# A change to a kernel

A Trainium2 kernel in Tile for eight cores. Each change is traced through the code before it is run; then its result is given, and at the end why.

## The inputs

From the reference program:

~~~python
kernel_name = 'mk_xattn_ffn_d1_seqx_r4_e00080'
~~~

The reference program's inputs, by name, type and shape, before any split over the cores:

~~~text
x: bfloat16 [16, 256, 512]
ctx_2048: bfloat16 [16, 256, 512]
L0_xattn_ssm_kernel: bfloat16 [32, 512]
L0_xattn_D: bfloat16 [32]
L0_ffn_gate_w: bfloat16 [512, 8]
L0_ffn_w_gate: bfloat16 [8, 512, 352]
L0_ffn_w_up: bfloat16 [8, 512, 352]
L0_ffn_w_down: bfloat16 [8, 352, 512]
L0_ffn_sw_gate: bfloat16 [512, 704]
L0_ffn_sw_up: bfloat16 [512, 704]
L0_ffn_sw_down: bfloat16 [704, 512]
~~~

## The kernel

This version passes the check below.

~~~python
import concourse.bass as bass
import concourse.tile as tile
from concourse import mybir
from concourse.libnrt import PhysicalAddress, get_dma_mask_from_physical, logical_to_physical_core_id
from concourse.masks import make_identity
BF = mybir.dt.bfloat16
F32 = mybir.dt.float32
I32 = mybir.dt.int32
U32 = mybir.dt.uint32
ACT = mybir.ActivationFunctionType
OP = mybir.AluOpType
AX = mybir.AxisListType
ET = mybir.EngineType
AXES = ("core_a", "core_b", "hbm")
EPS = 1e-5
def input_shard_spec():
    return {
        "x": (None, AXES, None),
        "ctx_2048": (None, AXES, None),
        "L0_xattn_ssm_kernel": (AXES, None),
        "L0_xattn_D": (AXES,),
    }
def with_ap(ap, dims, extra=0):
    return bass.AP(ap.tensor, ap.offset + extra, [list(ap.ap[0])] + [list(d) for d in dims])
def kernel(tc, ins, outs):
    nc = tc.nc
    x, ctx = ins["x"], ins["ctx_2048"]
    kern, Dv = ins["L0_xattn_ssm_kernel"], ins["L0_xattn_D"]
    gw = ins["L0_ffn_gate_w"]
    wg, wu, wd = ins["L0_ffn_w_gate"], ins["L0_ffn_w_up"], ins["L0_ffn_w_down"]
    sg, su, sd = ins["L0_ffn_sw_gate"], ins["L0_ffn_sw_up"], ins["L0_ffn_sw_down"]
    out = outs[0]
    import contextlib
    with contextlib.ExitStack() as es:
        P = es.enter_context(tc.sbuf_pool(name="persist", bufs=1))
        W = es.enter_context(tc.sbuf_pool(name="weights", bufs=1))
        dram = es.enter_context(tc.tile_pool(name="dram", bufs=1, space=bass.MemoryType.DRAM))
        C = 104
        xt = [P.tile([128, 512], BF, name=f"xt{h}") for h in range(4)]
        ct = [P.tile([128, 512], BF, name=f"ct{h}") for h in range(4)]
        kpad = dram.tile([4, 640], BF, name="kpad")
        zt = P.tile([4, 128], BF, name="zt")
        nc.vector.memset(zt[:], 0.0)
        zw = P.tile([128, 128], BF, name="zw")
        nc.vector.memset(zw[:], 0.0)
        H = P.tile([128, 4, 512], BF, name="H")
        dcol = P.tile([128, 4], BF, name="dcol")
        def load(eng, dst, src, h):
            eng.dma_start(out=dst[h][:], in_=src[:, h * 8:(h + 1) * 8, :].rearrange("b j l -> j b l"))
        nc.sync.dma_start(out=kpad[:, 128:640], in_=kern[:, :])
        nc.scalar.dma_start(out=kpad[:, 0:128], in_=zt[:])
        load(nc.sync, ct, ctx, 0)
        nc.sync.dma_start(out=dcol[:], in_=bass.AP(Dv[:].tensor, Dv[:].offset, [[0, 128], [1, 4]]))
        k0 = kpad[0:1, 128:640]
        load(nc.sync, xt, x, 0)
        load(nc.sync, ct, ctx, 1)
        mhalf = P.tile([128, 1], F32, name="mhalf")
        nc.vector.memset(mhalf[:], -0.5)
        warm = P.tile([128, 1], F32, name="warm")
        nc.scalar.activation(out=warm[:], in_=mhalf[:], func=ACT.Silu)
        nc.scalar.dma_start(out=H[:, 0, :], in_=bass.AP(k0.tensor, k0.offset - 127, [[1, 128], [1, 512]]))
        nc.scalar.dma_start(out=H[:, 1:4, :], in_=bass.AP(k0.tensor, k0.offset + 640 - 127, [[1, 128], [640, 3], [1, 512]]))
        load(nc.sync, xt, x, 1)
        for h in (2, 3):
            load(nc.sync, ct, ctx, h)
            load(nc.sync, xt, x, h)
        ident = P.tile([128, 128], BF, name="ident")
        make_identity(nc, ident[:])
        anti = P.tile([128, 128], BF, name="anti")
        nc.gpsimd.memset(anti[:], 0.0)
        nc.gpsimd.affine_select(out=anti[:], in_=anti[:], pattern=[[1, 128]], compare_op=OP.not_equal,
                                fill=1.0, base=-127, channel_multiplier=1)
        dcolf = P.tile([128, 4], F32, name="dcolf")
        nc.vector.tensor_copy(dcolf[:], dcol[:])
        dd = P.tile([128, 4, 128], BF, name="dd")
        def mkdd(h):
            (nc.gpsimd if h >= 2 else nc.vector).tensor_scalar(out=dd[:, h, :], in0=ident[:], scalar1=dcolf[:, h:h + 1], scalar2=None, op0=OP.mult)
        Yd = [dram.tile([512, 512], BF, name=f"Yd{g}") for g in range(2)]
        xnD = dram.tile([256, 512], BF, name="xnD")
        gws = W.tile([128, 4, 8], BF, name="gws")
        nc.sync.dma_start(out=gws[:], in_=gw[:, :].rearrange("(k p) e -> p k e", p=128))
        sgw = W.tile([128, 4, 704], BF, name="sgw")
        suw = W.tile([128, 4, 704], BF, name="suw")
        sdw = W.tile([128, 6, 512], BF, name="sdw")
        nc.sync.dma_start(out=sgw[:], in_=sg[:, :].rearrange("(k p) f -> p k f", p=128))
        nc.sync.dma_start(out=suw[:], in_=su[:, :].rearrange("(k p) f -> p k f", p=128))
        nc.sync.dma_start(out=sdw[:, 0:5, :], in_=sd[0:640, :].rearrange("(k p) f -> p k f", p=128))
        nc.sync.dma_start(out=sdw[0:64, 5, :], in_=sd[640:704, :])
        wgs, wus, wds, wdt = [], [], [], []
        WG = W.tile([128, 8, 4, 352], BF, name="WG")
        WU = W.tile([128, 8, 4, 352], BF, name="WU")
        WD = W.tile([128, 8, 3, 512], BF, name="WD")
        for e in range(8):
            nc.sync.dma_start(out=WG[:, e], in_=wg[e].rearrange("(k p) f -> p k f", p=128))
            nc.sync.dma_start(out=WU[:, e], in_=wu[e].rearrange("(k p) f -> p k f", p=128))
            nc.sync.dma_start(out=WD[:, e, 0:2, :], in_=wd[e][0:256, :].rearrange("(k p) f -> p k f", p=128))
            nc.sync.dma_start(out=WD[32:128, e, 2, :], in_=wd[e][256:352, :])
            wgs.append(WG[:, e]); wus.append(WU[:, e]); wds.append(WD[:, e])
        for g in range(2):
            nc.sync.dma_start(out=Yd[g][:, :].rearrange("(p a) f -> p (a f)", p=128), in_=with_ap(zw[:], [[0, 16], [1, 128]]))
        iotaf = P.tile([128, 256], F32, name="iotaf")
        nc.gpsimd.iota(iotaf[:], pattern=[[1, 256]], base=0, channel_multiplier=0, allow_small_or_imprecise_dtypes=True)
        iota0 = P.tile([128, 256], BF, name="iota0")
        iota1 = P.tile([128, C], BF, name="iota1")
        pcol = P.tile([128, 1], F32, name="pcol")
        nc.gpsimd.iota(pcol[:], pattern=[[0, 1]], base=0, channel_multiplier=1, allow_small_or_imprecise_dtypes=True)
        ones = P.tile([128, 128], BF, name="ones")
        nc.vector.memset(ones[:], 1.0)
        tri = P.tile([128, 128], BF, name="tri")
        nc.gpsimd.affine_select(out=tri[:], in_=ones[:], pattern=[[1, 128]], compare_op=OP.is_gt,
                                fill=0.0, base=0, channel_multiplier=-1)
        io8 = P.tile([128, 2, 8], F32, name="io8")
        nc.gpsimd.iota(io8[:], pattern=[[0, 2], [1, 8]], base=0, channel_multiplier=0, allow_small_or_imprecise_dtypes=True)
        ebase = P.tile([128, 2, 8], F32, name="ebase")
        nc.vector.memset(ebase[:], 2.718281828459045)
        Rm = []
        for g in range(2):
            r = P.tile([128, 2, 8, 6], BF, name=f"Rm{g}")
            nc.vector.memset(r[:, :, :, 3:4], 1.0)
            for h in range(2):
                nc.vector.memset(r[:, h, :, 1:2], 128.0 * h)
            Rm.append(r)
        stat = P.tile([128, 8, 6], F32, name="stat")
        mv = P.tile([128, 8, 2], F32, name="mv")
        ve = P.tile([128, 8, 1], F32, name="ve")
        rstd = P.tile([128, 8, 1], F32, name="rstd")
        nmr = P.tile([128, 8, 1], F32, name="nmr")
        def ln_a(i, src):
            nc.vector.bn_stats(out=stat[:, i, :], in_=src)
            nc.vector.bn_aggr(out=mv[:, i, :], in_=stat[:, i, :])
            nc.vector.tensor_scalar(out=ve[:, i, :], in0=mv[:, i, 1:2], scalar1=EPS, scalar2=None, op0=OP.add)
            nc.gpsimd.tensor_tensor(out=rstd[:, i, :], in0=ve[:, i, :], in1=mhalf[:], op=OP.pow)
        def ln_b(i, src, dst):
            nc.vector.tensor_scalar(out=dst, in0=src, scalar1=mv[:, i, 0:1], scalar2=rstd[:, i, :],
                                    op0=OP.subtract, op1=OP.mult)
        x2 = [P.tile([128, 512], F32, name=f"x2_{h}") for h in range(4)]
        xn = [P.tile([128, 512], BF, name=f"xn{h}") for h in range(4)]
        xnT = [P.tile([128, 4, 256], BF, name=f"xnT{g}") for g in range(2)]
        fin = [P.tile([128, 512], BF, name=f"fin{h}") for h in range(4)]
        comb = [P.tile([128, 2, 8], F32, name=f"comb{g}") for g in range(2)]
        combo = [P.tile([128, 2, 8], F32, name=f"combo{g}") for g in range(2)]
        posm = [P.tile([128, 2, 8], F32, name=f"posm{g}") for g in range(2)]
        flag = P.tile([128, 2], F32, name="flag")
        flagi = P.tile([128, 1], I32, name="flagi")
        ps = es.enter_context(tc.psum_pool(name="ps", bufs=6))
        pacc = es.enter_context(tc.psum_pool(name="pacc", bufs=2))
        F = es.enter_context(tc.sbuf_pool(name="ffn", bufs=2))
        aes = contextlib.ExitStack()
        A = aes.enter_context(tc.sbuf_pool(name="att", bufs=2))
        def hi6(m):
            return 64 if m == 5 else 128
        def bank(name="bank"):
            return ps.tile([128, 512], F32, name="bank", tag="bank")
        def bankT():
            return ps.tile([128, 1024], BF, name="bankT", tag="bank")
        G = [P.tile([128, 512], BF, name=f"G{h}") for h in range(4)]
        kTs, qTs, kvs, Ys = {}, {}, {}, {}
        def toep(h):
            gp = bank()
            nc.tensor.matmul(gp[:, 0:128], lhsT=ident[:], rhs=dd[:, h, :], start=True, stop=False)
            nc.tensor.matmul(gp[:, 0:128], lhsT=anti[:], rhs=H[:, h, 0:128], start=False, stop=True)
            nc.tensor.matmul(gp[:, 128:512], lhsT=anti[:], rhs=H[:, h, 128:512], start=True, stop=True)
            if h == 0:
                nc.scalar.copy(out=G[h][:, 0:128], in_=gp[:, 0:128])
                nc.scalar.copy(out=G[h][:, 128:512], in_=gp[:, 128:512])
            else:
                nc.scalar.copy(out=G[h][:], in_=gp[:])
        def wrapT(src, dst, dve=False):
            tp = bankT()[:, 0:512].rearrange("p (l a b) -> p l a b", l=4, a=8)
            for l in range(4):
                nc.tensor.transpose(tp[:, l].rearrange("p a b -> p (a b)"), src[:, l * 128:(l + 1) * 128], ident[:])
            if dve:
                nc.vector.tensor_copy(dst[:, :, 0:8, :], tp)
            else:
                nc.scalar.copy(out=dst[:, :, 0:8, :], in_=tp)
        def wr(dst):
            nc.vector.tensor_copy(dst[:, :, 8:12, :], dst[:, :, 0:4, :])
        qn = {}
        def tk(h):
            kTs[h] = A.tile([128, 4, 12, 16], BF, name="kT", bufs=3)
            wrapT(ct[h][:], kTs[h], dve=(h == 0))
        def qa(h):
            ln_a(h, xt[h][:])
        def qb(h):
            qn[h] = A.tile([128, 512], BF, name="q")
            ln_b(h, xt[h][:], qn[h][:])
        def tq(h):
            qTs[h] = A.tile([128, 4, 12, 16], BF, name="qT", bufs=3)
            wrapT(qn[h][:], qTs[h])
        def kvf(h, parts=1):
            kv = kvs[h] = A.tile([128, 4, 5, 128], BF, name="kv", bufs=3)
            kb = kTs[h][:]
            n = 4 // parts
            for i in range(parts):
                nc.vector.tensor_tensor(
                    out=kv[:, i * n:(i + 1) * n], in0=with_ap(kb, [[192, n], [0, 5], [1, 128]], extra=i * n * 192),
                    in1=with_ap(kb, [[192, n], [16, 5], [1, 128]], extra=i * n * 192), op=OP.mult)
        Bs = {}
        def conv(h, lts, later=None, last=3):
            kv = kvs[h]
            if lts[0] == 0:
                Ys[h] = A.tile([128, 4, 5, 128], BF, name="Y")
                Bs[h] = bank()
            Y = Ys[h]
            Bv = Bs[h][:].rearrange("p (l f) -> p l f", l=4)
            for lt in lts:
                Aps = bank()
                for mt in range(lt + 1):
                    d = lt - mt
                    lw = G[h][:, d * 128:(d + 1) * 128]
                    nc.tensor.matmul(Aps[:], lhsT=lw, rhs=kv[:, mt, 0:4, :], start=(mt == 0), stop=(mt == lt))
                    nc.tensor.matmul(Bv[:, lt, 0:64], lhsT=lw, rhs=kv[:, mt, 4, 0:64], start=(mt == 0), stop=(mt == lt))
                cp = [(Y[:, lt, 0:4, :].rearrange("p a b -> p (a b)"), Aps[:])]
                if lt == last:
                    cp.append((Y[:, :, 4, 0:64], Bv[:, :, 0:64]))
                for (dst, src) in cp:
                    if later is None:
                        nc.scalar.copy(out=dst, in_=src)
                    else:
                        later.append((dst, src))
        Zs, Os = {}, {}
        def zA(h):
            qT, Y = qTs[h], Ys[h]
            Zp = A.tile([128, 4, 5, 128], BF, name="Zp")
            nc.vector.tensor_tensor(out=Zp[:, :, 0:4, :], in0=with_ap(qT[:], [[192, 4], [16, 4], [1, 128]]), in1=Y[:, :, 0:4, :], op=OP.mult)
            nc.vector.tensor_tensor(out=Zp[:, :, 4, :].rearrange("p l (r f) -> p l r f", r=2),
                                    in0=with_ap(qT[:], [[192, 4], [64, 2], [1, 64]], extra=64),
                                    in1=with_ap(Y[:], [[640, 4], [0, 2], [1, 64]], extra=512), op=OP.mult)
            Zs[h] = [Zp, None]
        def zB(h):
            qT, Y = qTs[h], Ys[h]
            Zn = A.tile([128, 4, 3, 8, 16], BF, name="Zn")
            Yv = Y[:].rearrange("p l d (j b) -> p l d j b", b=16)
            for d in (1, 2, 3):
                nc.vector.tensor_tensor(out=Zn[:, :, d - 1, d:8, :], in0=qT[:, :, 0:8 - d, :], in1=Yv[:, :, d, 0:8 - d, :], op=OP.mult)
                nc.vector.tensor_tensor(out=Zn[:, :, d - 1, 0:d, :], in0=qT[:, :, 8 - d:8, :], in1=Yv[:, :, d, 8 - d:8, :], op=OP.mult)
            Zs[h][1] = Zn
        def o(h):
            Zp, Zn = Zs[h]
            O = Os[h] = pacc.tile([128, 512], F32, name="acc") if h < 3 else bank()
            for lt in range(4):
                if h < 2:
                    nc.tensor.matmul(O[:, lt * 128:(lt + 1) * 128], lhsT=ident[:], rhs=xt[h][:, lt * 128:(lt + 1) * 128], start=True, stop=False)
                for e in range(8):
                    lw = Zp[:, lt, e, :] if e < 5 else Zn[:, lt, e - 5].rearrange("p a b -> p (a b)")
                    nc.tensor.matmul(O[:, lt * 128:(lt + 1) * 128], lhsT=lw, rhs=ident[:], start=(e == 0 and h >= 2), stop=(e == 7))
        def fx(h):
            i = 4 + h
            if h >= 2:
                nc.vector.tensor_tensor(out=x2[h][:], in0=Os[h][:], in1=xt[h][:], op=OP.add)
            ln_a(i, (x2 if h >= 2 else Os)[h][:])
            nc.gpsimd.tensor_scalar(out=nmr[:, i, :], in0=rstd[:, i, :], scalar1=mv[:, i, 0:1], scalar2=-1.0, op0=OP.mult, op1=OP.mult)
        def xnf(h):
            i = 4 + h
            nc.scalar.activation(out=xn[h][:], in_=(x2 if h >= 2 else Os)[h][:], func=ACT.Identity, scale=rstd[:, i, :], bias=nmr[:, i, :])
        def xT(h):
            tp = bankT()[:, 0:512].rearrange("p (l a) -> p l a", l=4)
            for l in range(4):
                nc.tensor.transpose(tp[:, l], xn[h][:, l * 128:(l + 1) * 128], ident[:])
            nc.scalar.copy(out=xnT[h // 2][:, :, (h % 2) * 128:(h % 2 + 1) * 128], in_=tp)
        idw = {}
        ixs = {}
        idg = P.tile([128, 8, 1], I32, name="idg")
        p4096 = P.tile([128, 1], F32, name="p4096")
        Ss = {}
        R = [dict() for _ in range(2)]
        def logits(g):
            rp = R[g]["rp"] = bank()
            lg = rp[:, 0:16].rearrange("p (h e) -> p h e", h=2)
            for h in range(2):
                for k in range(4):
                    nc.tensor.matmul(lg[:, h, :], lhsT=xnT[g][:, k, h * 128:(h + 1) * 128], rhs=gws[:, k, :], start=(k == 0), stop=(k == 3))
        def rtop(g):
            lg = R[g]["rp"][:, 0:16].rearrange("p (h e) -> p h e", h=2)
            ls = F.tile([128, 2, 8], F32, name="ls")
            nc.vector.tensor_copy(ls[:], lg)
            mx = R[g]["mx"] = F.tile([128, 2, 8], F32, name="mx")
            mi = F.tile([128, 2, 8], U32, name="mi")
            for h in range(2):
                nc.vector.max(out=mx[:, h, :], in_=ls[:, h, :])
            ex = R[g]["ex"] = F.tile([128, 2, 8], F32, name="ex")
            nc.vector.tensor_tensor(out=ex[:], in0=mx[:], in1=mx[:, :, 0:1].to_broadcast([128, 2, 8]), op=OP.subtract)
            nc.gpsimd.tensor_tensor(out=ex[:], in0=ebase[:], in1=ex[:], op=OP.pow)
            for h in range(2):
                nc.vector.max_index(mi[:, h, :], mx[:, h, :], ls[:, h, :])
            mif = F.tile([128, 2, 2], F32, name="mif")
            nc.vector.tensor_copy(mif[:], mi[:, :, 0:2])
            ohs = R[g]["ohs"] = []
            for k in range(2):
                oh = F.tile([128, 2, 8], F32, name=f"oh{k}")
                nc.vector.tensor_tensor(out=oh[:], in0=io8[:], in1=mif[:, :, k:k + 1].to_broadcast([128, 2, 8]), op=OP.is_equal)
                ohs.append(oh)
            M = R[g]["M"] = F.tile([128, 2, 8], BF, name="M")
            nc.vector.tensor_tensor(out=M[:], in0=ohs[0][:], in1=ohs[1][:], op=OP.add)
        def ranks(g):
            rp, M = R[g]["rp"], R[g]["M"]
            rk = rp[:, 32:48].rearrange("p (h e) -> p h e", h=2)
            nc.tensor.matmul(rk[:, 0, :], lhsT=tri[:], rhs=M[:, 0, :], start=True, stop=True)
            nc.tensor.matmul(rk[:, 1, :], lhsT=ones[:], rhs=M[:, 0, :], start=True, stop=False)
            nc.tensor.matmul(rk[:, 1, :], lhsT=tri[:], rhs=M[:, 1, :], start=False, stop=True)
            nc.tensor.matmul(rp[:, 64:72], lhsT=ones[:], rhs=M[:, 0, :], start=True, stop=False)
            nc.tensor.matmul(rp[:, 64:72], lhsT=ones[:], rhs=M[:, 1, :], start=False, stop=True)
            nc.vector.scalar_tensor_tensor(out=posm[g][:], in0=rk, scalar=1.0, in1=M[:], op0=OP.add, op1=OP.mult)
            nc.vector.tensor_reduce(out=flag[:, g:g + 1], in_=rp[:, 64:72], op=OP.max, axis=AX.X)
            Ss[g] = F.tile([128, 2, 8, C], BF, name="S")
        def selS(g, e):
            eng = nc.gpsimd if (g == 0 and e >= 4) or (g == 1 and e == 0) else nc.vector
            for h in range(2):
                eng.tensor_scalar(out=Ss[g][:, h, e, :], in0=iota1[:], scalar1=posm[g][:, h, e:e + 1], scalar2=None, op0=OP.is_equal)
        def soft(g):
            ex, ohs = R[g]["ex"], R[g]["ohs"]
            sm = F.tile([128, 2, 1], F32, name="sm")
            nc.vector.tensor_reduce(out=sm[:], in_=ex[:], op=OP.add, axis=AX.X)
            nc.vector.reciprocal(sm[:], sm[:])
            wk = F.tile([128, 2, 2], F32, name="wk")
            nc.vector.tensor_tensor(out=wk[:], in0=ex[:, :, 0:2], in1=sm[:].to_broadcast([128, 2, 2]), op=OP.mult)
            t0 = F.tile([128, 2, 8], F32, name="t0")
            nc.vector.tensor_tensor(out=comb[g][:], in0=ohs[0][:], in1=wk[:, :, 0:1].to_broadcast([128, 2, 8]), op=OP.mult)
            nc.vector.tensor_tensor(out=t0[:], in0=ohs[1][:], in1=wk[:, :, 1:2].to_broadcast([128, 2, 8]), op=OP.mult)
            nc.vector.tensor_tensor(out=comb[g][:], in0=comb[g][:], in1=t0[:], op=OP.add)
            c4 = comb[g][:].rearrange("p h (e o) -> p h e o", o=1)
            nc.vector.tensor_copy(Rm[g][:, :, :, 2:3], ohs[1][:].rearrange("p h (e o) -> p h e o", o=1))
            nc.vector.tensor_copy(Rm[g][:, :, :, 4:5], c4)
            nc.vector.tensor_tensor(out=Rm[g][:, :, :, 5:6], in0=c4, in1=Rm[g][:, :, :, 4:5], op=OP.subtract)
            nc.vector.scalar_tensor_tensor(out=combo[g][:], in0=posm[g][:], scalar=float(C), in1=comb[g][:], op0=OP.is_gt, op1=OP.mult)
        def ids(g, es_=(0, 8)):
            lo, hi = es_
            ip = bank()
            for e in range(lo, hi):
                for h in range(2):
                    nc.tensor.matmul(ip[0:C, e * 6:e * 6 + 6], lhsT=Ss[g][:, h, e, :], rhs=Rm[g][:, h, e, :], start=(h == 0), stop=(h == 1))
            if lo == 0:
                idw[g] = F.tile([128, 8, 3], F32, name="idw")
                ixs[g] = F.tile([128, 8, 1], I32, name="ixs")
            iw = idw[g][0:C, lo:hi, :]
            nc.vector.tensor_reduce(out=iw, in_=ip[0:C, lo * 6:hi * 6].rearrange("p (e a b) -> p e a b", e=hi - lo, a=3), op=OP.add, axis=AX.X)
            t = F.tile([128, 8, 1], F32, name="ixt")[0:C, lo:hi, :]
            nc.vector.tensor_scalar(out=t, in0=iw[:, :, 1:2], scalar1=0.5, scalar2=p4096[0:C, :], op0=OP.is_lt, op1=OP.mult)
            nc.vector.scalar_tensor_tensor(out=t, in0=iw[:, :, 0:1], scalar=2.0, in1=t, op0=OP.mult, op1=OP.add)
            if g == 1:
                nc.vector.tensor_copy(idg[0:C], iw[:, :, 0:1])
            nc.vector.scalar_tensor_tensor(out=ixs[g][0:C, lo:hi, :], in0=iw[:, :, 1:2], scalar=-1.0, in1=t, op0=OP.add, op1=OP.add)
        acc = {}
        shT = {}
        sgs = {}
        sgu = W.tile([128, 4, 128], BF, name="sgu")
        def mksgu():
            nc.gpsimd.tensor_copy(sgu[:, :, 64:128], sgw[:, :, 640:704])
            nc.gpsimd.tensor_copy(sgu[:, :, 0:64], suw[:, :, 640:704])
        def sgp(g, m):
            if m == 0:
                shT[g] = F.tile([128, 6, 256], BF, name="shT", bufs=2)
            o = m * 128
            p = bank()
            if m == 5:
                for k in range(4):
                    nc.tensor.matmul(p[:, 0:256], lhsT=sgu[:, k, :], rhs=xnT[g][:, k, :], start=(k == 0), stop=(k == 3))
                sl = F.tile([128, 256], BF, name="sl", bufs=3)
                nc.scalar.activation(out=sl[0:64], in_=p[64:128, 0:256], func=ACT.Silu)
                sgs[g, m] = (p, sl)
                return
            for k in range(4):
                nc.tensor.matmul(p[:, 0:256], lhsT=sgw[:, k, o:o + 128], rhs=xnT[g][:, k, :], start=(k == 0), stop=(k == 3))
            for k in range(4):
                nc.tensor.matmul(p[:, 256:512], lhsT=suw[:, k, o:o + 128], rhs=xnT[g][:, k, :], start=(k == 0), stop=(k == 3))
            sl = F.tile([128, 256], BF, name="sl", bufs=3)
            nc.scalar.activation(out=sl[:], in_=p[:, 0:256], func=ACT.Silu)
            sgs[g, m] = (p, sl)
        def sgh(g, m, h):
            if h == 0:
                if m == 0:
                    shT[g] = F.tile([128, 6, 256], BF, name="shT", bufs=2)
                sgs[g, m] = (bank(), F.tile([128, 256], BF, name="sl", bufs=3))
            p, sl = sgs[g, m]
            o, c = m * 128, h * 128
            for (w, q) in ((sgw, 0), (suw, 256)):
                for k in range(4):
                    nc.tensor.matmul(p[:, q + c:q + c + 128], lhsT=w[:, k, o:o + 128], rhs=xnT[g][:, k, c:c + 128], start=(k == 0), stop=(k == 3))
            if h == 1:
                nc.scalar.activation(out=sl[:], in_=p[:, 0:256], func=ACT.Silu)
        def sgq(g, m, h):
            p, o, c = bank(), m * 128, h * 128
            for (w, q) in ((sgw, 0), (suw, 128)):
                for k in range(4):
                    nc.tensor.matmul(p[:, q:q + 128], lhsT=w[:, k, o:o + 128], rhs=xnT[g][:, k, c:c + 128], start=(k == 0), stop=(k == 3))
            sl = F.tile([128, 256], BF, name="sl", bufs=3)
            nc.scalar.activation(out=sl[:, 0:128], in_=p[:, 0:128], func=ACT.Silu)
            sgs[g, m, h] = (p, sl)
        def sgqm(g, m, h):
            p, sl = sgs[g, m, h]
            nc.vector.tensor_tensor(out=shT[g][:, m, h * 128:(h + 1) * 128], in0=p[:, 128:256], in1=sl[:, 0:128], op=OP.mult)
        def sgm(g, m):
            p, sl = sgs[g, m]
            if m == 5:
                nc.vector.tensor_tensor(out=shT[g][0:64, m, :], in0=p[0:64, 0:256], in1=sl[0:64], op=OP.mult)
                return
            nc.vector.tensor_tensor(out=shT[g][:, m, :], in0=p[:, 256:512], in1=sl[:], op=OP.mult)
        def sd_(g, ts, ms=(0, 1, 2, 3, 4, 5)):
            for t in ts:
                if ms[0] == 0:
                    acc[g, t] = pacc.tile([128, 512], F32, name="acc")
                a = acc[g, t]
                for m in ms:
                    nc.tensor.matmul(a[:], lhsT=shT[g][0:hi6(m), m, t * 128:(t + 1) * 128], rhs=sdw[0:hi6(m), m, :], start=(m == 0), stop=(g == 0 and m == 5))
        ND = (8, 3)
        xgT, hTs, ys, STs = {}, {}, {}, {}
        xss = {}
        def gather(e):
            xs = xss[e] = RP[0].tile([128, 512], BF, name="xs", bufs=5)
            nc.gpsimd.indirect_dma_start(out=xs[0:C, :], out_offset=None, in_=xnD[:, :],
                                         in_offset=bass.IndirectOffsetOnAxis(ap=idg[0:C, e, :], axis=0), bounds_check=255, oob_is_err=False)
        def disp(g, e):
            if g == 1:
                tp = bankT()[:, 0:4 * C].rearrange("p (k c) -> p k c", k=4)
                for k in range(4):
                    nc.tensor.transpose(tp[:, k, :], xss[e][0:C, k * 128:(k + 1) * 128], ident[0:C, 0:C])
                xg = xgT[g, e] = F.tile([128, 4, C], BF, name="xg", bufs=3)
                nc.vector.tensor_copy(xg[:], tp)
                return
            p = bank()
            pv = p[:, 0:4 * C].rearrange("p (k c) -> p k c", k=4)
            for k in range(4):
                for h in range(2):
                    nc.tensor.matmul(pv[:, k, :], lhsT=xn[2 * g + h][:, k * 128:(k + 1) * 128], rhs=Ss[g][:, h, e, :], start=(h == 0), stop=(h == 1))
            xg = xgT[g, e] = F.tile([128, 4, C], BF, name="xg", bufs=3)
            if g == 0 and e >= 2:
                nc.scalar.copy(out=xg[:], in_=pv)
            else:
                nc.vector.tensor_copy(xg[:], pv)
        def selT(g, e):
            if e < ND[g]:
                return
            ST = STs[g, e] = RP[0].tile([128, 256], BF, name=f"ST{g}", bufs=8 - ND[g])
            nc.vector.tensor_scalar(out=ST[0:C], in0=iota0[0:C], scalar1=idw[g][0:C, e, 0:1], scalar2=None, op0=OP.is_equal)
        def gateup(g, e):
            pg, pu = bank(), bank()
            for (p, w) in ((pg, wgs[e]), (pu, wus[e])):
                for m in range(3):
                    o = m * 128 if m < 2 else 224
                    for k in range(4):
                        nc.tensor.matmul(p[:, m * C:(m + 1) * C], lhsT=w[:, k, o:o + 128], rhs=xgT[g, e][:, k, :], start=(k == 0), stop=(k == 3))
            sl = F.tile([128, 3 * C], BF, name="slr")
            nc.scalar.activation(out=sl[:], in_=pg[:, 0:3 * C], func=ACT.Silu)
            hT = hTs[g, e] = F.tile([128, 3, C], BF, name="hTr", bufs=3)
            nc.vector.tensor_tensor(out=hT[:].rearrange("p m c -> p (m c)"), in0=pu[:, 0:3 * C], in1=sl[:], op=OP.mult)
        def down(g, e):
            p = bank()
            for m in range(3):
                nc.tensor.matmul(p[0:C, :], lhsT=hTs[g, e][:, m, :], rhs=wds[e][:, m, :], start=(m == 0), stop=(m == 2))
            y = ys[g, e] = (RP[0].tile([128, 512], BF, name="y1", bufs=8 - ND[g]) if e >= ND[g] else F.tile([128, 512], BF, name="y0", bufs=4))
            nc.scalar.activation(out=y[0:C], in_=p[0:C, :], func=ACT.Copy, scale=idw[g][0:C, e, 2:3])
            if e < ND[g]:
                nc.gpsimd.indirect_dma_start(out=Yd[g][:, :], out_offset=bass.IndirectOffsetOnAxis(ap=ixs[g][0:C, e, :], axis=0),
                                             in_=y[0:C, :], in_offset=None, bounds_check=511, oob_is_err=False)
        Yl = {}
        def yload(g, eng):
            for t in range(2):
                Yl[g, t] = RP[0].tile([128, 2, 512], BF, name="Yl", bufs=3)
                eng.dma_start(out=Yl[g, t][:], in_=Yd[g][t * 256:(t + 1) * 256, :].rearrange("(p k) f -> p k f", k=2))
        def yadd(g, ts=(0, 1)):
            for t in ts:
                h = 2 * g + t
                nc.vector.tensor_tensor(out=x2[h][:], in0=x2[h][:], in1=Yl[g, t][:, 0, :], op=OP.add)
                nc.vector.tensor_tensor(out=(fin if g == 0 else x2)[h][:], in0=x2[h][:], in1=Yl[g, t][:, 1, :], op=OP.add)
        def x2acc(t):
            nc.vector.tensor_tensor(out=x2[t][:], in0=acc[0, t][:], in1=x2[t][:], op=OP.add)
        def x2cp(t):
            nc.scalar.copy(out=x2[t][:], in_=Os[t][:])
        def combine(g, e, ts=(0, 1)):
            if e < ND[g]:
                return
            for t in ts:
                nc.tensor.matmul(acc[g, t][:], lhsT=STs[g, e][0:C, t * 128:(t + 1) * 128], rhs=ys[g, e][0:C, :], start=False, stop=(e == 7))
        def final(g, ts=(0, 1)):
            for t in ts:
                h = 2 * g + t
                nc.vector.tensor_tensor(out=fin[h][:], in0=acc[g, t][:], in1=x2[h][:], op=OP.add)
        def consts():
            nc.vector.tensor_copy(iota0[:], iotaf[:])
            nc.vector.tensor_scalar(out=p4096[:], in0=pcol[:], scalar1=4096.0, scalar2=None, op0=OP.add)
            nc.vector.tensor_scalar(out=iota1[:], in0=iotaf[:, 0:C], scalar1=1.0, scalar2=None, op0=OP.add)
            for g in range(2):
                nc.vector.tensor_copy(Rm[g][:, :, :, 0:1].rearrange("p a b c -> p (a b c)"), pcol[:].to_broadcast([128, 16]))
        RP = []
        def step(g, i, extra=None, extra2=None):
            if i + 2 < 8: disp(g, i + 2)
            if i + 1 < 8: gateup(g, i + 1)
            if i + 1 < 8: selT(g, i + 1)
            if extra: extra()
            if i < 8: down(g, i)
            if extra2: extra2()
            if i >= 1: combine(g, i - 1, (0,))
        mg = tc.manual_schedule(engines={ET.PE, ET.DVE, ET.Activation, ET.Pool})
        mg.__enter__()
        mkdd(0)
        junk = pacc.tile([128, 512], F32, name="acc")
        def heat(n):
            for _ in range(n):
                nc.tensor.matmul(junk[:], lhsT=zw[:], rhs=with_ap(zw[:], [[0, 4], [1, 128]]), start=True, stop=True)
        heat(7)
        tk(0); heat(3); wr(kTs[0]); kvf(0, 4); toep(0); mkdd(1); tk(1); heat(1); wr(kTs[1]); qa(0); kvf(1); mkdd(2); mkdd(3); qb(0); qa(1)
        for c in range(4):
            nc.gpsimd.memset(WD[0:32, 2 * c:2 * c + 2, 2, :], 0.0)
        conv(0, [0, 1]); toep(1); tk(2); wr(kTs[2]); conv(0, [2]); kvf(2); conv(0, [3]); qb(1)
        mksgu()
        conv(1, [0, 1]); tq(0); wr(qTs[0]); qa(2); zA(0); zB(0); toep(2); tk(3); conv(1, [2, 3]); tq(1); qb(2); wr(qTs[1]); toep(3)
        conv(2, [0, 1, 2, 3]); zA(1); zB(1); wr(kTs[3]); kvf(3); o(0); fx(0); tq(2); o(1); conv(3, [0, 1]); xnf(0); fx(1); wr(qTs[2])
        later = []
        conv(3, [3], later, 2); xT(0); conv(3, [2], later, 2); xnf(1); nc.scalar.copy(out=later[0][0], in_=later[0][1]); qa(3); zA(2); qb(3); sgh(0, 0, 0); sgh(0, 1, 0); xT(1); sgh(0, 2, 0)
        for (dst, src) in later[1:]:
            nc.scalar.copy(out=dst, in_=src)
        logits(0); zB(2); consts(); sgh(0, 0, 1); x2cp(0); x2cp(1); rtop(0); sgh(0, 1, 1); sgm(0, 0); tq(3); sgh(0, 2, 1); ranks(0); sgm(0, 1); wr(qTs[3]); o(2)
        zA(3); selS(0, 0); selS(0, 1); sgp(0, 3); sgm(0, 2); zB(3); sgp(0, 4); sgm(0, 3); fx(2); disp(0, 0); selS(0, 4); selS(0, 5); sgm(0, 4)
        sgp(0, 5); o(3); sgm(0, 5); soft(0); selS(0, 2); selS(0, 3); xnf(2)
        disp(0, 1); fx(3); selS(0, 6); selS(0, 7); sd_(0, [0]); gateup(0, 0); xT(2); ids(0, (0, 4)); selT(0, 0); xnf(3); sd_(0, [1]); x2acc(0); x2acc(1)
        def e0():
            logits(1); rtop(1); ids(0, (4, 8))
        def e1():
            ranks(1)
            nc.vector.tensor_tensor(out=flag[:, 0:1], in0=flag[:, 0:1], in1=flag[:, 1:2], op=OP.max)
            nc.vector.tensor_scalar(out=flagi[:], in0=flag[:, 0:1], scalar1=float(C) + 0.5, scalar2=None, op0=OP.is_gt)
            selS(1, 0)
        def ss(*a):
            for e in a:
                selS(1, e)
        def e2():
            soft(1)
            ss(1, 2)
        def e5():
            ids(1)
            gather(0)
            gather(1)
        extras = {0: lambda: xT(3), 1: e1, 2: e2, 3: lambda: ss(3, 4), 4: lambda: ss(5, 6, 7), 5: e5, 6: lambda: (gather(2), gather(3))}
        for i in range(7):
            step(0, i, extras.get(i), e0 if i == 0 else None)
            if i == 2:
                aes.close()
                RP.append(es.enter_context(tc.sbuf_pool(name="recvp", bufs=1)))
                recv = [RP[0].tile([128, 8, 512], BF, name=f"recv{h}") for h in range(4)]
            if i == 1:
                for t in range(2):
                    nc.sync.dma_start(out=xnD[t * 128:(t + 1) * 128, :], in_=xn[2 + t][:])
        rv = nc.values_load(flagi[0:1, 0:1], min_val=0, max_val=1)
        sgp(1, 0); down(0, 7); sgm(1, 0); yload(0, nc.sync); sgp(1, 1); sgm(1, 1); sgp(1, 2); sgm(1, 2)
        with tc.If(rv > 0):
            with tc.For_i(0, 8) as e:
                for g in range(2):
                    hT = F.tile([128, 3, 256], BF, name="ohT")
                    for m in range(3):
                        o = m * 128 if m < 2 else 224
                        p = bank()
                        for (w, q0) in ((WG, 0), (WU, 256)):
                            for k in range(4):
                                nc.tensor.matmul(p[:, q0:q0 + 256], lhsT=w[:, bass.ds(e, 1), k, o:o + 128].rearrange("p a f -> p (a f)"),
                                                 rhs=xnT[g][:, k, :], start=(k == 0), stop=(k == 3))
                        sl = F.tile([128, 256], BF, name="sl", bufs=3)
                        nc.scalar.activation(out=sl[:], in_=p[:, 0:256], func=ACT.Silu)
                        nc.vector.tensor_tensor(out=hT[:, m, :], in0=p[:, 256:512], in1=sl[:], op=OP.mult)
                    for t in range(2):
                        p = bank()
                        for m in range(3):
                            nc.tensor.matmul(p[:], lhsT=hT[:, m, t * 128:(t + 1) * 128],
                                             rhs=WD[:, bass.ds(e, 1), m, :].rearrange("p a f -> p (a f)"), start=(m == 0), stop=(m == 2))
                        x2t = x2[2 * g + t]
                        nc.vector.scalar_tensor_tensor(out=x2t[:], in0=p[:], scalar=combo[g][:, t, bass.ds(e, 1)], in1=x2t[:], op0=OP.mult, op1=OP.add)
        mg.__exit__(None, None, None)
        ov = out[:, :, :].rearrange("b (c h j) l -> c h j b l", c=8, h=4)
        def store(hs):
            last = hs[0] >= 2
            for h in hs:
                (nc.scalar if last else nc.sync).dma_start(out=ov[0, h], in_=fin[h][:])
            for h in hs:
                for c in range(1, 8):
                    (nc.gpsimd if last and c >= 5 else nc.sync).dma_start(out=ov[c, h], in_=recv[h][:, c, :])
        def exchange(cc, hs, send=True, wait=True):
            for arm in tc.SwitchCoreId(([ET.Pool, ET.SP] if hs[0] < 2 else [ET.Pool, ET.SP, ET.Activation]) if wait else [ET.Pool]):
                rank = arm.logical % 8
                if rank == 0:
                    if send:
                        cc.wait_entry_barrier(synchronizes=[])
                    if not wait:
                        continue
                    tot = sum(bin(get_dma_mask_from_physical(
                        logical_to_physical_core_id(arm.logical - rank + c, arm.node_id_4), arm.pa.phys)).count("1") for c in range(1, 8))
                    for h in hs:
                        cc.wait_inc(cc.sems[h], tot, acquire=[recv[h][:]])
                    store(hs)
                elif send:
                    dphys = logical_to_physical_core_id(arm.logical - rank, arm.node_id_4)
                    dpa = PhysicalAddress.from_phys(dphys)
                    mask = get_dma_mask_from_physical(arm.pa.phys, dphys)
                    for h in hs:
                        cc.remote_dma(recv[h][:, rank, :], fin[h][:], remote_sem=cc.sems[h],
                                      pid=dpa.pnc, routing_id=dpa.rid, dma_engine_mask=mask)
        eng = {ET.PE, ET.DVE, ET.Activation, ET.Pool}
        with tc.collective(replica_groups=[list(range(8))], shared_outs=[r[:] for r in recv], sems=4) as cc:
            with tc.manual_schedule(engines=eng):
                gather(4); gather(5)
                sgq(1, 3, 0); disp(1, 0); sgq(1, 4, 0); sgqm(1, 3, 0); disp(1, 1); gather(6); gather(7); sgp(1, 5); sgqm(1, 4, 0); gateup(1, 0); sgm(1, 5); sd_(1, [0])
                step(1, 0); step(1, 1, lambda: yadd(0, (0,))); step(1, 2, lambda: yadd(0, (1,)))
                yload(1, nc.gpsimd)
            exchange(cc, [0, 1], wait=False)
            with tc.manual_schedule(engines=eng):
                step(1, 3)
            exchange(cc, [0, 1], send=False)
            with tc.manual_schedule(engines=eng):
                for i in range(4, 7):
                    step(1, i)
                down(1, 7); combine(1, 6, (0,)); sgq(1, 3, 1); yadd(1, (0,)); combine(1, 7, (0,)); final(1, (0,)); sgq(1, 4, 1); sgqm(1, 3, 1)
                sd_(1, [1], (0, 1, 2, 5)); sgqm(1, 4, 1); yadd(1, (1,))
                for e in range(7):
                    combine(1, e, (1,))
                sd_(1, [1], (3, 4)); combine(1, 7, (1,))
                final(1, (1,))
            exchange(cc, [2, 3])
~~~

## The check

Each version is built for the chip and then run in the instruction-level simulator with its race detector on. The run must end, and the outputs must be finite and agree with the reference within bounds. A version can fail by a data race, a semaphore race, a deadlock, NaN or inf, wrong values, a read of memory that it has not written, or a refusal by the build. The simulator fills memory that was never written with NaN and refuses most reads of bytes that still belong to an earlier tile. Tile gives a tile its slot at its first write; tiles of one tag take their slots in the order in which the code first writes them, while other ready work may be reordered; a deadlock over slots is found when the kernel is built.

## Change 1, to the kernel above

~~~diff
--- before.py
+++ after.py
@@ -347,11 +347,16 @@
         def mksgu():
             nc.gpsimd.tensor_copy(sgu[:, :, 64:128], sgw[:, :, 640:704])
             nc.gpsimd.tensor_copy(sgu[:, :, 0:64], suw[:, :, 640:704])
-        def sgp(g, m):
+        def sga(g, m):
+            p = sgs[g, m]
+            sl = F.tile([128, 256], BF, name="sl", bufs=3)
+            nc.scalar.activation(out=sl[:], in_=p[:, 0:256], func=ACT.Silu)
+            sgs[g, m] = (p, sl)
+        def sgp(g, m, act=True):
             if m == 0:
                 shT[g] = F.tile([128, 6, 256], BF, name="shT", bufs=2)
             o = m * 128
-            p = bank()
+            p = bank() if act else pacc.tile([128, 512], F32, name="acc")
             if m == 5:
                 for k in range(4):
                     nc.tensor.matmul(p[:, 0:256], lhsT=sgu[:, k, :], rhs=xnT[g][:, k, :], start=(k == 0), stop=(k == 3))
@@ -363,9 +368,9 @@
                 nc.tensor.matmul(p[:, 0:256], lhsT=sgw[:, k, o:o + 128], rhs=xnT[g][:, k, :], start=(k == 0), stop=(k == 3))
             for k in range(4):
                 nc.tensor.matmul(p[:, 256:512], lhsT=suw[:, k, o:o + 128], rhs=xnT[g][:, k, :], start=(k == 0), stop=(k == 3))
-            sl = F.tile([128, 256], BF, name="sl", bufs=3)
-            nc.scalar.activation(out=sl[:], in_=p[:, 0:256], func=ACT.Silu)
-            sgs[g, m] = (p, sl)
+            sgs[g, m] = p
+            if act:
+                sga(g, m)
         def sgh(g, m, h):
             if h == 0:
                 if m == 0:
@@ -541,7 +546,7 @@
                 for t in range(2):
                     nc.sync.dma_start(out=xnD[t * 128:(t + 1) * 128, :], in_=xn[2 + t][:])
         rv = nc.values_load(flagi[0:1, 0:1], min_val=0, max_val=1)
-        sgp(1, 0); down(0, 7); sgm(1, 0); yload(0, nc.sync); sgp(1, 1); sgm(1, 1); sgp(1, 2); sgm(1, 2)
+        sgp(1, 0); down(0, 7); sgm(1, 0); yload(0, nc.sync); sgp(1, 1); sgm(1, 1); sgp(1, 2, False)
         with tc.If(rv > 0):
             with tc.For_i(0, 8) as e:
                 for g in range(2):
@@ -595,7 +600,7 @@
         eng = {ET.PE, ET.DVE, ET.Activation, ET.Pool}
         with tc.collective(replica_groups=[list(range(8))], shared_outs=[r[:] for r in recv], sems=4) as cc:
             with tc.manual_schedule(engines=eng):
-                gather(4); gather(5)
+                sga(1, 2); sgm(1, 2); gather(4); gather(5)
                 sgq(1, 3, 0); disp(1, 0); sgq(1, 4, 0); sgqm(1, 3, 0); disp(1, 1); gather(6); gather(7); sgp(1, 5); sgqm(1, 4, 0); gateup(1, 0); sgm(1, 5); sd_(1, [0])
                 step(1, 0); step(1, 1, lambda: yadd(0, (0,))); step(1, 2, lambda: yadd(0, (1,)))
                 yload(1, nc.gpsimd)
~~~

### Trace

1. The diff, hunk by hunk.
 - Hunk 1 adds `sga(g, m)`, which takes the raw PSUM tile from `sgs[g, m]`, allocates an `sl` tile (pool F, 3 slots), runs the Silu on `p[:, 0:256]` and stores `(p, sl)`. `sgp` gains `act=True`; with `act=False`, `p` comes from `pacc`, name `acc`, 2 slots, instead of `bank()`.
 - Hunk 2 replaces the tail of `sgp` by `sgs[g, m] = p` and a conditional `sga(g, m)`.
 - Hunk 3 turns `sgp(1, 2); sgm(1, 2)` before the `If` into `sgp(1, 2, False)`.
 - Hunk 4 puts `sga(1, 2); sgm(1, 2)` at the head of the first manual schedule inside the collective.

2. Names and call order. `sgs`, `F` and `pacc` are all bound before any call. For the default callers `sgp(0, 3)`, `sgp(0, 4)`, `sgp(1, 0)` and `sgp(1, 1)`, the sequence is the same as before: bank, eight matmuls, `sl`, Silu, tuple. For m == 5 the early branch still allocates its own `sl`, stores the tuple and returns, with `p = bank()` because `act` is True there. `sga` is never called on an entry that is already a tuple: for (1, 2) the entry is the raw tile, then `sga` makes it a tuple, and `sgm(1, 2)` unpacks it. `sgh` covers only g = 0 and keys its own entries. No unpacking error remains.

3. Slots of tag `acc`: does the new tile get one, and does it block a later one? First writes in code order: junk (heat), Os[0], Os[1], Os[2], acc[0,0], acc[0,1], then the new p, then acc[1,0], acc[1,1]. `Os[3]` is a bank because of `if h < 3`. When p is first written, a slot must be free of acc[0,0] or acc[0,1]. The matmuls of `sd_(0, ...)` end with `stop=(g == 0 and m == 5)`, and the only readers are `x2acc(0); x2acc(1)`, on VectorE, before the step loop. `combine(0, e)` returns at `if e < ND[g]` since ND[0] is 8, and neither `final(0)` nor any other read of acc[0, t] is printed. So both slots are released well before `sgp(1, 2, False)`.

4. Onward from there: p holds one slot through the `If`. acc[1,0] is first written in `sd_(1, [0])`, which takes the other slot, the one left by the other acc[0, t]. acc[1,0] lives until `final(1, (0,))`. acc[1,1] is first written in `sd_(1, [1], (0, 1, 2, 5))` and takes p's slot. p's last reader is `sgm(1, 2)`, at the head of the first collective schedule, three schedules earlier. Does any instruction needed by `sgm(1, 2)` stand behind acc[1,1]? The Silu needs only p's PE matmuls and an `sl` slot; both precede. There is no cycle.

5. Is the data order right: who writes `shT[1][:, 2, :]` before it is read? Previously `sgm(1, 2)` before the `If`; now `sgm(1, 2)` after it. First readers are the matmuls of `sd_(1, [0])`, which loop m over 0 to 5. In code order that call is at the end of the next line, after `sga(1, 2); sgm(1, 2)`, so Tile sees a true write before the read and supplies the wait. m = 3 and 4 come from `sgqm` and m = 5 from `sgm(1, 5)`, unchanged. The tile `shT[1]` itself is allocated in `sgp(1, 0)`, with 2 slots for g = 0 and 1.

6. Does the `If`/`For_i` body damage p? The body's PSUM tiles are all `bank()` from pool `ps`, 6 slots, while p lies in `pacc`, 2 slots: 6 + 2 = 8 banks, each [128, 512] F32 being exactly 2 KiB. No loop matmul can clear or set bits in p's bank; the Trainium skill's PSUM page limits a `first_mm` clear to the bank holding the output. The body writes its own `ohT`, `sl` and `x2`, none of which feeds p, and reads `xnT[g]` without altering it.

7. Is the semaphore state across the loop a hazard, since the back edge resets semaphores? Tile generates those waits, and values already cross this block: `Yl[0, t]` is loaded by `yload(0, nc.sync)` before it and read by `yadd` after it, and `shT[1][:, 0, :]` is written on VectorE before and read by TensorE after. The default back edge drains and barriers all engines before a reset, so a taken loop finishes p's matmuls. If the branch is skipped, no reset occurs in that body, and the ordinary tracked dependency from the PE write to the ACT read applies. The new crossing is of the same tracked kind, TensorE to ScalarE and VectorE.

8. Slots of `sl`: the order is (1,0), (1,1), then six per trip inside the body, then the one from `sga`. The readers of the first two, `sgm(1, 0)` and `sgm(1, 1)`, stand before the `If`. The body's `sl` tiles are each read by the next multiply. The new one is read by `sgm(1, 2)` at once; the following `sgq(1, 3, 0)`, `sgq(1, 4, 0)` and `sgp(1, 5)` take slots in turn with `sgqm(1, 3, 0)`, `sgqm(1, 4, 0)` and `sgm(1, 5)` releasing them. For `sgp(1, 5)`, at most three are live, as (1,2) is already released by the earlier VectorE multiply.

9. Slots of `bank`: one allocation leaves the sequence. In front of the `If`, (1,0) and (1,1) and `down(0, 7)` are all consumed in code. In the collective, `sgq` holds two, `disp` one each, `sgp(1, 5)` one, and `gateup(1, 0)` two, with `sgqm(1, 3, 0)` and the `disp` copies releasing early. p adds nothing to it.

10. Engine legality and PSUM collisions. ScalarE reads `p[:, 0:256]` to bf16 SBUF, then VectorE reads `p[:, 256:512]` with `sl` as its SBUF input: one PSUM input, legal. Both touch the same bank, but the multiply needs the Silu's `sl`, so they are ordered. In p, the second group's `start=True` clears bits of the first group only after that group has ended, and the data stays.

11. In-order queues at the head of the collective: ScalarE gets the Silu before the `sgq` Silus, VectorE the multiply before `sgqm`, and the gathers are on Pool. `sga` and `sgm` touch neither `recv` nor `fin`, so the exchange is unaffected. No SBUF tile is added.

12. Weighing: no fault found. The riskiest new access is the ScalarE read of p after the `If`, from a tile of the two-slot `acc` tag. It is closed by `x2acc(0); x2acc(1)` freeing both slots beforehand and by `sgm(1, 2)` preceding `sd_(1, [1], ...)`. What remains is a builder limit on a PSUM tile held open over a runtime branch, which nothing printed suggests. The forecast is that the version passes.

Verdict before the run: it passes the check (chance of passing: 91 in 100).

### Result

The version passed the check.

## Why change 1 passed

A near version deadlocked:

~~~text
concourse.bass_interp.DeadlockException: Deadlock detected!
Tile xs_1663 (needed by I-1666, InstDMACopy from kernel.py::415) is waiting for a slot of tag 'xs' (without tag= or offset=, a tile's tag is its name) of pool 'recvp' (bufs=5); all of that tag's slots are held by xs_1418, xs_1422, xs_1465, xs_1469, xs_1659.
Tile bank_1557 (needed by I-1543, BassTileConditionalBlock from kernel.py::550) is waiting for a slot of tag 'bank' (without tag= or offset=, a tile's tag is its name) of pool 'ps' (bufs=6); only 1 of that tag's slots is held (by bank_1534), but this control-flow block can't start until as many are free as its body uses.
[cut]
~~~

From that version to this one:

~~~diff
--- before.py
+++ after.py
@@ -357,5 +357,5 @@
                 shT[g] = F.tile([128, 6, 256], BF, name="shT", bufs=2)
             o = m * 128
-            p = bank()
+            p = bank() if act else pacc.tile([128, 512], F32, name="acc")
             if m == 5:
                 for k in range(4):
~~~

The risk is holding the tile of `sgp(1, 2, False)` open across the `If`: its readers, `sga(1, 2)` and `sgm(1, 2)`, come after the block. What keeps this safe is `p = bank() if act else pacc.tile([128, 512], F32, name="acc")`.

The near version has `p = bank()`. Its message says the control-flow block waits for `bank` although only bank_1534 is held, because it "can't start until as many are free as its body uses". That rule comes from the message. By the code, each trip of the body writes ten `bank` tiles (2 × (3 + 2)) through six slots, so one held slot likely leaves too few. bank_1534 is likely `p`. Its release needs the Silu and multiply behind the block, so the wait is circular. The xs wait follows likely from it: `gather(5)` is the sixth `xs` tile for five slots, and the first is freed by `disp(1, 0)`, also behind the block.

Here the body writes no `acc` tile, so `p` takes none of its slots. `sga` also allocates `sl` after the block; the body uses that tag too. The two `acc` slots suffice: `x2acc(0); x2acc(1)` empties them first, and `sgm(1, 2)` precedes `sd_(1, [1], (0, 1, 2, 5))`. The unchanged kernel ran `sgm(1, 2)` before the `If`.

On a chip. No chip run of this version is shown, and a pass in the simulator leaves that open.

The trace in hindsight. Steps 3, 4 and 6 decided it: `acc` has room, and the body writes `bank` and not `acc`. Step 6 used that only for banks and written-bits. The block's demand for free slots, which the near version broke, was never tested.

Step 4, "three schedules earlier", is false: `sd_(1, [1], (0, 1, 2, 5))` stands in the third manual schedule of the collective and `sgm(1, 2)` in the first, so two. The conclusion survives.

Step 12 left a builder limit on a PSUM tile held over a branch as a guess. The message shows such a limit, per tag the body uses, and the pass settles that an `acc` tile escapes it.

To carry over. When a change moves a tile's last reader past an `If` or loop, check whether the body writes new tiles of that tile's tag: the block starts only when as many slots are free as its body uses for them, so a tile that can be released only behind it deadlocks the build if it leaves too few.
